# A change to a kernel

A Trainium2 kernel in raw Bass. Each change is traced through the code before it is run; then its result is given, and at the end why.

## The inputs

From the reference program:

~~~python
kernel_name = 'mk_lm_tower_d1_tok_ids1024_r4_e93758'
~~~

The reference program's inputs, by name, type and shape:

~~~text
x: int32 [16, 1024]
L0_tok_weight: float32 [256, 50257]
L0_tok_bias: float32 [256]
L0_attn_w_qkv: float32 [768, 256]
L0_attn_b_qkv: float32 [768]
L0_attn_w_out: float32 [256, 256]
L0_attn_b_out: float32 [256]
L0_ffn_gate_w: float32 [16, 256]
L0_ffn_w1: float32 [16, 256, 512]
L0_ffn_w2: float32 [16, 512, 256]
~~~

## The kernel

This version passes the check below. Parts that the changes do not touch are left out, as marked.

~~~python
from contextlib import ExitStack
import concourse.bass as bass
from concourse import mybir
P = 128
F32 = mybir.dt.float32
F32R = mybir.dt.float32r
BF16 = mybir.dt.bfloat16
I32 = mybir.dt.int32
U32 = mybir.dt.uint32
ALU = mybir.AluOpType
ACT = mybir.ActivationFunctionType
AX = mybir.AxisListType
EPS = 1e-5
HEADS = 16
HD = 16
G = 4
HG = HEADS // G
C = 256
CC = C // P
N = 1024
NT = N // P
E_ = 16
F = 512
FC = F // P
STEPS = 2 * NT * 2
WIN = G * STEPS
LEAD = 42
PAIR = 2
HALF = P // PAIR
# ... lines 30 to 32 left out
K_TERMS = (0, 1, 0)
ROW = C + 2
TE = 5
# ... lines 36 to 38 left out
QK_AT = (0, 32, 64, 100)
# ... lines 40 to 49 left out
STAT1_AT = (22, 23, 32, 33, 34, 35, 36, 37, 38)
# ... lines 51 to 76 left out
SMALL = table_of_small_work()
def small_work(t):
    return SMALL.get(t)
def wait(eng, sem, value):
    if value > 0:
        eng.wait_ge(sem, value)
def attention_and_routing(nc, dram, NB, CAP):
    SLOTS = E_ * CAP
    SB = CAP // TE // P
    ctx = ExitStack()
    with ctx:
        def sb(name, shape, dt=F32):
            return ctx.enter_context(nc.sbuf_tensor(name, shape, dt))
        def sem(name):
            return ctx.enter_context(nc.semaphore(name))
        ident = sb("ident", [P, P])
        before_bf = sb("before_bf", [P, P], BF16)
        ones_bf = sb("ones_bf", [P, P], BF16)
# ... lines 95 to 98 left out
        wqk = sb("wqk", [P, CC, G, P])
        wv = sb("wv", [P, CC, C])
        wo = sb("wo", [P, CC, C])
        gw = sb("gw", [P, CC, 32])
        b_qk = sb("b_qk", [P, G])
# ... lines 104 to 106 left out
        b_tok = sb("b_tok", [P, C])
        tok = sb("tok", [P, NT], I32)
        emb = sb("emb", [P, NT, C])
        stat1 = sb("stat1", [P, NT, 6])
        mv1 = sb("mv1", [P, NT, 2])
        rstd1 = sb("rstd1", [P, NT])
        xn = sb("xn", [P, NT, C])
        xnT = sb("xnT", [P, CC, N])
        qk_full = sb("qk_full", [P, N])
        qk_part = [sb(f"qk_part{i}", [P, N], F32R) for i in range(2)]
        q_stack = [sb(f"q_stack{g}", [P, PAIR * N], F32R) for g in range(G)]
        k_stack = [sb(f"k_stack{g}", [P, PAIR * N], F32R) for g in range(G)]
# ... lines 119 to 121 left out
        max_part = sb("max_part", [P, 2 * PAIR, 2, PAIR * NT], F32R)
        max_rows = sb("max_rows", [2 * HG * NT, P])
        probs = [sb(f"probs{i}", [P, HG, 512]) for i in range(2)]
        oT = sb("oT", [P, 2, 512])
        rsum = sb("rsum", [P, 2, 4 * HG])
        o_n = sb("o_n", [P, NT, C])
        turned = sb("turned", [P, CC, N])
        base = sb("base", [P, NT, C])
        h2 = sb("h2", [P, NT, C])
# ... lines 131 to 133 left out
        xn2 = sb("xn2", [P, NT, ROW])
        gate_t = sb("gate_t", [P, 2 * P])
        gate_e = sb("gate_e", [P, NT, E_])
        gate_p = sb("gate_p", [P, NT, E_])
# ... lines 138 to 142 left out
        hot = [sb(f"hot{k}", [P, NT, E_]) for k in range(2)]
        hot_bf = sb("hot_bf", [P, NT, E_], BF16)
        carry_bf = sb("carry_bf", [P, E_], BF16)
        hot_sum = sb("hot_sum", [P, E_])
        picked = [sb(f"picked{k}", [P, NT, E_]) for k in range(2)]
        rank = sb("rank", [P, NT, 2])
# ... lines 149 to 151 left out
        var1_sb = sb("var1_sb", [P, NT])
        var2_sb = sb("var2_sb", [P, NT])
        s2_ps = ctx.enter_context(nc.psum_tensor("s2_ps", [P, 3, 512], F32))
        s1_ps = ctx.enter_context(nc.psum_tensor("s1_ps", [P, 3, 512], F32))
        o_ps = ctx.enter_context(nc.psum_tensor("o_ps", [P, 512], F32))
        m_ps = ctx.enter_context(nc.psum_tensor("m_ps", [P, 512], F32))
        consts = sem("consts")
# ... lines 159 to 165 stand in the diff
        rstd1_s = sem("rstd1_s")
        xn_s = sem("xn_s")
        x_turn = sem("x_turn")
        xT_s = sem("xT_s")
        qk_s = sem("qk_s")
        qk_fulls = sem("qk_fulls")
        qk_out = sem("qk_out")
        split_s = sem("split_s")
        stack_in = [sem(f"stack_in{g}") for g in range(G)]
# ... lines 175 to 180 left out
        max_turn = sem("max_turn")
        max_rows_s = sem("max_rows_s")
# ... lines 183 to 186 left out
        oT_s = sem("oT_s")
        o_turn = sem("o_turn")
        rsum_s = sem("rsum_s")
        on_s = sem("on_s")
        on_turn = sem("on_turn")
# ... lines 192 to 198 left out
        h2_s = sem("h2_s")
# ... lines 200 to 204 left out
        x2_turn = sem("x2_turn")
        x2T_s = sem("x2T_s")
        gate_mm = sem("gate_mm")
        gate_t_s = sem("gate_t_s")
# ... lines 209 to 221 left out
        BLOCKS = E_ * TE
        CONSTS = 11 + G
        def taken(work, w):
            name, lu, part = work
            u, b = w * G + lu, w + lu // G
            return {
                "o_turn": (on_s, u * 2 + part + 1), "qk": (qk_out, u * 2 + part // 2 + 1), "v": (v_s, u * 2 + part + 1),
                "max_turn": (max_rows_s, u + 1), "on_turn": (onT_s, b * 4 + part + 1), "out": (h2_s, b * NT + part + 1),
                "x_turn": (xT_s, b * 4 + part + 1), "x2_turn": (x2T_s, b * 4 + part + 1), "gate": (gate_s if part else gate_t_s, b + 1),
                "rank": (picked_s, b * 2 + 2),
            }[name]
        def windows(window):
            for w in range(-1, NB + 1):
# ... lines 235 to 240 stand in the diff
                for dst, src in ((wqk, dram["wqk"]), (wv, dram["wv"]), (wo, dram["wo"]), (gw, dram["gw"]), (b_qk, dram["b_qk"]), (b_v, dram["b_v"])):
                    sp.dma_start(dst.ap(), src).then_inc(loads, 16)
                for dst, src in ((b_tok, dram["b_tok"]), (b_o, dram["b_o"])):
                    sp.dma_start(dst[:, :], src.rearrange("(a n) -> a n", a=1).broadcast_to((P, C))).then_inc(loads, 16)
                def window(w, flags):
                    prv, cur, nxt = flags
# ... lines 247 to 253 stand in the diff
                            if at == 0:
                                sp.wait_ge(consts, CONSTS)
                                sp.dma_start(dram["spare"], empty[:, :, 0:C]).then_inc(zeroed, 16)
                            if at % 5 in (1, 3) and at // 5 * 2 + at % 5 // 2 < BLOCKS:
# ... lines 258 to 265 stand in the diff
                                for r in range(PAIR):
# ... lines 267 to 274 stand in the diff
                                sp.dma_start(q_stack[(g + 1) % G][HALF * r + KQ:HALF * r + KS, :].bitcast(F32),
                                             max_rows[32 * r:32 * r + 32, :]).then_inc(max_in[(g + 1) % G], 16)
                        if t == OUT_AT[-1] + 2 and prv:
                            wait(sp, h2_s, w * NT)
                            sp.dma_start(dram["out"][w - 1], h2[:, :, :]).then_inc(h2_st, 16)
                windows(window)
                wait(sp, h2_st, 16 * NB)
            @block.gpsimd
            def _(pool):
                pool.memset(ident[:, :], 0.0).then_inc(consts, 1)
                pool.memset(ones_bf[:, :], 1.0).then_inc(consts, 1)
                pool.memset(minus_half[:, :], -0.5).then_inc(consts, 1)
                pool.memset(empty[:, :, :], 0.0).then_inc(consts, 1)
                pool.memset(carry_bf[:, :], 0.0).then_inc(consts, 1)
                pool.iota(expert_iota[:, :], pattern=[[1, E_]], base=0, channel_multiplier=0,
# ... lines 290 to 292 left out
                pool.memset(max_part[:, :, :, :].bitcast(F32), 0.0).then_inc(consts, 1)
                pool.wait_ge(consts, 8)
                pool.iota(empty[:, :, C], pattern=[[P, SB]], base=NB * N, channel_multiplier=1,
# ... lines 296 to 300 left out
                for g in range(G):
                    pool.memset(v_sb[:, g, :, :, HD:32], 0.0).then_inc(v_init, 1)
# ... lines 303 to 307 left out
                def spread(mv, var, rstd, stat_done, var_done, rstd_done, b):
                    wait(pool, stat_done, b * (2 * NT) + 2 * NT)
                    pool.tensor_scalar(var, mv[:, :, 1], EPS, None, ALU.add).then_inc(var_done, 1)
# ... lines 311 to 313 left out
                def normalise(src, mv, rstd, dst, out_done, n):
                    pool.tensor_scalar(dst[:, n, 0:C], src[:, n, :], mv[:, n, 0:1], rstd[:, n:n + 1],
                                       ALU.subtract, ALU.mult).then_inc(out_done, 1)
                def parts_of_maxima(u):
                    pool.wait_ge(row_max_s, u + 1)
                    wait(pool, max_turn, u)
                    by_row = row_max[:, :].rearrange("p (r j) -> p r j", r=PAIR)
                    pool.tensor_copy(max_part[:, 0:PAIR, 0, :], by_row).then_inc(parts_s, 1)
                    pool.wait_ge(parts_s, u * 2 + 1)
                    pool.tensor_tensor(max_part[:, 0:PAIR, 1, :], by_row, max_part[:, 0:PAIR, 0, :].bitcast(F32), ALU.subtract).then_inc(parts_s, 1)
                def window(w, flags):
                    prv, cur, nxt = flags
                    for t in range(WIN):
                        g, o = t // STEPS, t % STEPS
                        if t - QK_AT[g] in (4, 8) and here(flags, g + 2):
                            half, u = (t - QK_AT[g]) // 4 - 1, w * G + g + 2
                            cols = slice(512 * half, 512 * half + 512)
                            wait(pool, qk_fulls, u * 2 + half + 1)
                            wait(pool, qk_out, u * 2 + half + 1)
                            pool.tensor_tensor(qk_part[1][:, cols], qk_full[:, cols], qk_part[0][:, cols].bitcast(F32), ALU.subtract).then_inc(split_s, 1)
                        if t in GATHER_AT and nxt:
                            n = GATHER_AT.index(t)
                            if n == 0:
# ... lines 337 to 347 stand in the diff
                            wait(pool, base_s, w + 1)
                            pool.tensor_copy(h2[:, :, :], base[:, :, :]).then_inc(held_s, 1)
                        if t == BASE_AT and nxt:
# ... lines 351 to 357 stand in the diff
                            wait(pool, x_turn, (w + 1) * 4)
                            spread(mv1, var1_sb[:, :], rstd1, stats1, var1, rstd1_s, w + 1)
                        if t in LN1_ROWS_AT and nxt and cur:
                            normalise(emb, mv1, rstd1, xn, xn_s, LN1_ROWS_AT.index(t))
                        if t == LN2_AT and prv:
                            wait(pool, x2_turn, (w - 1) * 4)
                            wait(pool, sent, (w - 1) * 16 * 2 * NT)
                            spread(mv2, var2_sb[:, :], rstd2, stats2, var2, rstd2_s, w - 1)
                        if t in LN2_ROWS_AT and prv and cur:
                            normalise(h2, mv2, rstd2, xn2, xn2_s, LN2_ROWS_AT.index(t))
                        if (t + LEAD) % STEPS == 1 and here(flags, (t + LEAD) // STEPS - 1):
                            parts_of_maxima(w * G + (t + LEAD) // STEPS - 1)
                        for k in range(2):
                            n = t - SEND_AT[k]
                            if not prv or not 0 <= n < NT:
# ... lines 373 to 376 left out
                            elif n == 0:
                                wait(pool, sent, (w * 2 - 1) * (16 * NT))
                                pool.tensor_copy(xn2[:, :, C + 1], weight2[:, :, 1]).then_inc(second_s, 1)
                                wait(pool, second_s, w)
                            for n in range(n, n + 1 if t < WIN - 1 else NT):
                                pool.indirect_dma_start(dram["slots"], bass.IndirectOffsetOnAxis(ap=slot_at[:, n, k:k + 1], axis=0),
                                                        xn2[:, n, :], None, bounds_check=SLOTS - 1, oob_is_err=False).then_inc(sent, 16)
# ... lines 384 to 386 left out
                wait(pool, sent, NB * 16 * 2 * NT)
            @block.scalar
            def _(act):
                def empty_small(t, w, flags):
                    work = small_work(t - 1)
                    if work is None or not here(flags, work[1]):
                        return
# ... lines 394 to 399 stand in the diff
                        half = part // 2
# ... lines 401 to 419 stand in the diff
                            "on_turn": (on_turn, onT_s, turned, gate_mm, b),
                            "x2_turn": (x2_turn, x2T_s, turned, out_mm, b * NT + NT),
                        }[name]
# ... lines 423 to 439 stand in the diff
                    for t in range(WIN):
                        g, o = t // STEPS, t % STEPS
                        for at, lu, nh in ((O_AT[0], g, 0), (O_AT[1], g - 1, 1)):
                            if o == at and here(flags, lu):
                                u = w * G + lu
                                act.wait_ge(av_s, u * NT * 2 + nh * NT + NT)
# ... lines 446 to 451 stand in the diff
                                wait(act, av_s, w * (WIN // 2) + t // 2 - 1)
                            for i in range(2):
                                act.wait_ge(s2_s, (w * WIN + t) * 2 + i + 1)
                                act.activation(probs[(t // 2) % 2][:, 2 * hp + i, :], s2_ps[:, ((w * WIN + t) * 2 + i) % RING, :], ACT.Exp,
                                               scale=HD ** -0.5).then_inc(exp_s, 1)
                act.wait_ge(loads, 16 * LOADS)
                windows(window)
            @block.vector
            def _(dve):
                def then(ins, s, value):
                    ins.then_inc(s, 1)
                    dve.wait_ge(s, value)
                def statistics(src, stat, mv, stat_done, b, n):
                    if n < NT:
                        dve.bn_stats(stat[:, n, :], src[:, n, :]).then_inc(stat_done, 1)
                    if n > 0:
                        wait(dve, stat_done, b * (2 * NT) + max(2 * n - 2, 1))
                        dve.bn_aggr(mv[:, n - 1, :], stat[:, n - 1, :]).then_inc(stat_done, 1)
                def normalise(src, mv, rstd, dst, rstd_done, out_done, b):
# ... lines 471 to 474 left out
                def choose_experts(b, at):
# ... lines 476 to 481 left out
                    elif at in (1, 2):
                        wait(dve, route, k + 2)
                        for n in range(4 * at - 4, 4 * at):
                            dve.max(top8[:, n, :], gate_p[:, n, :]).then_inc(route, 1)
                    elif at in (3, 4):
                        wait(dve, route, k + 2 + NT)
                        for n in range(4 * at - 12, 4 * at - 8):
                            dve.max_index(top8_at[:, n, :], top8[:, n, :], gate_p[:, n, :]).then_inc(route, 1)
                    elif at == 5:
                        dve.wait_ge(route, k2)
                        then(dve.tensor_tensor(gsum[:, :], top8[:, :, 0], top8[:, :, 1], ALU.add), route, k2 + 1)
                        then(dve.tensor_scalar(gsum[:, :], gsum[:, :], 1e-6, None, ALU.add), route, k2 + 2)
                        then(dve.reciprocal(gsum[:, :], gsum[:, :]), route, k2 + 3)
                        dve.tensor_tensor(weight2[:, :, :], top8[:, :, 0:2], gsum[:, :].unsqueeze(2).broadcast_to((P, NT, 2)),
                                          ALU.mult).then_inc(route, 1)
                        dve.tensor_copy(sel[:, :, :], top8_at[:, :, 0:2]).then_inc(route, 1)
                    elif at in (6, 7):
                        dve.wait_ge(route, k2 + 5)
                        dve.tensor_tensor(hot[at - 6][:, :, :], expert_iota[:, :].unsqueeze(1).broadcast_to((P, NT, E_)),
                                          sel[:, :, at - 6:at - 5].broadcast_to((P, NT, E_)), ALU.is_equal).then_inc(route, 1)
                    elif at == 8:
# ... lines 503 to 513 stand in the diff
                        dve.wait_ge(picked_s, b * 2 + 2)
                        for i in range(2):
                            dve.tensor_reduce(rank[:, :, i], picked[i][:, :, :], AX.X, ALU.add).then_inc(route2, 1)
                        dve.tensor_reduce(hot_sum[:, :], hot_bf[:, :, :].rearrange("p n e -> p e n"), AX.X, ALU.add).then_inc(route2, 1)
                    elif at == 2:
                        dve.wait_ge(route2, k + 3)
                        dve.tensor_tensor(carry_bf[:, :], carry_bf[:, :], hot_sum[:, :], ALU.add).then_inc(route2, 1)
                        dve.tensor_scalar(valid[:, :, :], rank[:, :, :], float(CAP), None, ALU.is_lt).then_inc(route2, 1)
                        dve.scalar_tensor_tensor(slot[:, :, :], sel[:, :, :], float(CAP), rank[:, :, :], ALU.mult, ALU.add).then_inc(route2, 1)
                    elif at == 3:
                        dve.wait_ge(route2, k + 6)
                        then(dve.scalar_tensor_tensor(slot[:, :, :], slot[:, :, :], float(SLOTS), valid[:, :, :], ALU.subtract, ALU.mult), route2, k + 7)
                        wait(dve, sent, b * 16 * 2 * NT)
                        dve.tensor_scalar(slot_at[:, :, :], slot[:, :, :], float(SLOTS), None, ALU.add).then_inc(slots_s, 1)
                        dve.tensor_copy(xn2[:, :, C], token[:, :]).then_inc(slots_s, 1)
                        dve.tensor_copy(xn2[:, :, C + 1], weight2[:, :, 0]).then_inc(slots_s, 1)
                    elif at == 4:
                        dve.wait_ge(slots_s, b * 3 + 3)
                        dve.tensor_scalar(token[:, :], token[:, :], float(N), None, ALU.add).then_inc(route2, 1)
                        dve.wait_ge(route2, k + 8)
                def empty_small(t, w, flags):
                    work = small_work(t - 1)
                    if work is None or not here(flags, work[1]):
# ... lines 537 to 545 stand in the diff
                            wait(dve, on_turn, b * 4)
                        dst = o_n[:, 4 * part:4 * part + 4, 64 * gb:64 * gb + 64].rearrange("p n (h d) -> p n h d", h=HG)
                        dve.tensor_tensor(dst, heads[:, :, :, 0:HD], sums.unsqueeze(3).broadcast_to((P, 4, HG, HD)), ALU.mult).then_inc(on_s, 1)
# ... lines 549 to 557 stand in the diff
                        g, o = t // STEPS, t % STEPS
                        ahead = t + LEAD
                        lu, step = ahead // STEPS, ahead % STEPS
                        empty_small(t, w, flags)
                        if here(flags, lu):
                            u = w * G + lu
                            for i in range(2):
                                dve.wait_ge(s1_s, u * 64 + step * 2 + i + 1)
                                at = S1_ROWS[i] * (PAIR * NT) + step // 2
                                dve.tensor_reduce(half_max[u % 2][:, at, step % 2:step % 2 + 1], s1_ps[:, (u * SC + step * 2 + i) % RING, :], AX.X, ALU.max).then_inc(s1_max, 1)
                        if step == 0 and here(flags, lu - 1):
                            u = w * G + lu - 1
                            dve.wait_ge(s1_max, (u + 1) * SC)
                            wait(dve, parts_s, u * 2)
                            dve.tensor_reduce(row_max[:, :], half_max[u % 2][:, :, :], AX.X, ALU.max).then_inc(row_max_s, 1)
                        if prv and (t - 3 in OUT_AT or t == OUT_AT[-1] + 4):
                            n = OUT_AT.index(t - 3) if t - 3 in OUT_AT else NT
                            wait(dve, h2_s, (w - 1) * NT + min(n + 1, NT))
                            if n == 0:
# ... lines 577 to 592 stand in the diff
                            normalise(h2, mv2, rstd2, xn2, rstd2_s, xn2_s, w - 1)
                        if GATE_AT[1] + 1 < t <= GATE_AT[1] + 10 and prv:
# ... lines 595 to 603 stand in the diff
                dve.wait_ge(b_mm, 1)
                dve.tensor_tensor(b_o[:, :], m_ps[:, 0:C], b_o[:, :], ALU.add).then_inc(b_o_s, 1)
# ... lines 606 to 630 stand in the diff
                    elif name == "v":
# ... lines 632 to 657 stand in the diff
                        if part == 0:
# ... lines 659 to 684 stand in the diff
                        g, o = t // STEPS, t % STEPS
                        nh, mt, hp = o // 16, (o % 16) // 2, o % 2
                        if here(flags, lu) and step == 0:
                            pe.wait_ge(stack_in[lu % G], (w + lu // G + 1) * 192)
                        if cur and o == 0:
                            pe.wait_ge(max_in[g], (w + 1) * 16 * PAIR)
                        def scores_for_max(i):
                            u, gb, r = w * G + lu, lu % G, S1_ROWS[i]
                            at, pair, n = HALF * r, step // (2 * NT), step // 2 % NT
                            cols = pair * N + step % 2 * 512
                            block = u * SC + 2 * step + i
                            wait(pe, s1_max, block - RING + 1)
                            pe.matmul(s1_ps[:, block % RING, :], q_stack[gb][at:at + KQ, pair * N + n * P:pair * N + n * P + P],
                                      k_stack[gb][at:at + KQ, cols:cols + 512], start=True, stop=True).then_inc(s1_s, 1)
                        def scores_less_max(r):
                            at, cols = HALF * r, hp * N + nh * 512
                            block = (w * WIN + t) * 2 + r
                            wait(pe, exp_s, block - RING + 1)
                            pe.matmul(s2_ps[:, block % RING, :], k_stack[g][at:at + KS, hp * N + mt * P:hp * N + mt * P + P],
                                      q_stack[g][at:at + KS, cols:cols + 512], start=True, stop=True).then_inc(s2_s, 1)
                        if cur:
# ... lines 706 to 709 left out
                        if cur:
                            scores_less_max(1)
                        work = small_work(t // 2 * 2)
                        lp = t // 2 - 1
                        halves = cur and not (work is not None and here(flags, work[1])) and 0 < lp % NT < NT - 1
                        if (t % 2 == 1 or halves) and (cur if lp >= 0 else prv):
                            q = w * (WIN // 2) + lp
                            g, mt = (lp // 16) % G, lp % NT
                            cols = slice(256 * (t % 2), 256 * (t % 2) + 256) if halves else slice(0, 512)
# ... lines 719 to 721 left out
                            if mt == 0:
                                wait(pe, oT_s, w * (2 * G) + lp // NT)
                            for hh in range(HG):
                                last = pe.matmul(o_ps[32 * hh:32 * hh + 32, cols], v_sb[:, g, mt, hh, :], probs[lp % 2][:, hh, cols],
                                                 start=(mt == 0), stop=(mt == NT - 1))
                            if t % 2 == 1:
                                last.then_inc(av_s, 1)
# ... lines 729 to 740 stand in the diff
                    last = pe.matmul(m_ps[:, 0:C], b_v_wide[:, c, :], wo[:, c, :], start=(c == 0), stop=(c == CC - 1))
                last.then_inc(b_mm, 1)
                pe.wait_ge(b_o_s, 1)
                windows(window)
def experts(nc, dram, CAP):
    ST = CAP // TE
    SB = ST // P
    YB = (SB + 1) // 2
    PAIRS = E_ // 2
    NI = E_ * TE
# ... lines 751 to 754 left out
    with ctx:
        def sb(name, shape, dt=F32):
            return ctx.enter_context(nc.sbuf_tensor(name, shape, dt))
        def sem(name):
            return ctx.enter_context(nc.semaphore(name))
        ident = sb("x_ident", [P, P])
        w1_raw = sb("w1_raw", [P, CC, F])
# ... lines 762 to 764 left out
        rows = [sb(f"rows{i}", [P, SB, ROW]) for i in range(2)]
# ... lines 766 to 771 left out
        turn_ps = ctx.enter_context(nc.psum_tensor("turn_ps", [P, CC, 512], F32))
        hid_ps = ctx.enter_context(nc.psum_tensor("hid_ps", [P, FC, 512], F32))
        y_ps = ctx.enter_context(nc.psum_tensor("y_ps", [P, 2, 512], F32))
# ... lines 775 to 793 left out
        with nc.Block() as block:
# ... lines 795 to 896 left out
            def _(pe):
                def turn(i, par, nth):
                    pe.wait_ge(rows_in[par], nth * 16)
                    wait(pe, rowsT_lo, i)
                    for c in range(CC):
                        for n in range(SB):
                            last = pe.transpose(turn_ps[:, c, n * P:(n + 1) * P], rows[par][:, n, c * P:(c + 1) * P], ident[:, :])
                    last.then_inc(turn_mm, 1)
                def first_product(i, par, e_par):
                    pe.wait_ge(rowsT_lo, i + 1)
                    for f in range(FC):
                        wait(pe, gelu_s, (i - 1) * (2 * FC) + 2 * f + 2)
                        terms = [(c, a, b) for c in range(CC) for a, b in PARTS]
                        for c, a, b in terms:
                            last = pe.matmul(hid_ps[:, f, 0:ST], w1[e_par][a][:, c, f * P:(f + 1) * P], rowsT[par][b][:, c, :],
                                             start=((c, a, b) == terms[0]), stop=((c, a, b) == terms[-1]))
                        last.then_inc(hid_mm, 1)
                def second_product(i, par, e_par, w_parts):
                    pe.wait_ge(hid_lo, i * FC + FC)
                    pe.wait_ge(w_lo, w_parts)
                    for q in range(YB):
                        wait(pe, y_s, (i - 1) * YB + q + 1)
                        for n in range(2 * q, min(2 * q + 2, SB)):
                            terms = [(f, a, b) for f in range(FC) for a, b in PARTS]
                            for f, a, b in terms:
                                last = pe.matmul(y_ps[:, q, (n % 2) * C:(n % 2) * C + C], hid[par][a][:, f, n * P:(n + 1) * P],
                                                 w2[e_par][b][:, f, :], start=((f, a, b) == terms[0]), stop=((f, a, b) == terms[-1]))
                        last.then_inc(y_mm, 1)
                def body(j, first, last):
                    for k in range(2 * TE):
# ... lines 927 to 930 left out
                        if not (last and k == 2 * TE - 1):
                            nth = j * TE + (k + 1) // 2 + 1
# ... lines 933 to 939 left out
def lm_tower(nc, a, NB):
    CAP = int(1.25 * NB * N * 2 / E_)
    SLOTS = E_ * CAP
    ST = CAP // TE
# ... lines 944 to 990 left out
~~~

## The check

Each version is built for the chip and then run in the instruction-level simulator with its race detector on. The run must end, and the outputs must be finite and agree with the reference within bounds. A version can fail by a data race, a semaphore race, a deadlock, NaN or inf, wrong values, a read of memory that it has not written, or a refusal by the build. The simulator fills memory that was never written with NaN and refuses most reads of bytes that still belong to an earlier tile. The race detector takes semaphore waits and drains, with what follows from them, as order. Queue order serves between TensorE's matmuls and transposes, except in the row-tile case below; on another engine it does not order a compute instruction's write after an earlier compute instruction's read, whatever the distance. It also counts as data races, when nothing orders them, two engines on one PSUM bank and 32-partition quadrant, reads included; two matmuls from different row tiles of one tiling mode into one bank and quadrant; and two Pool instructions in which different Q7 cores both read or both write the same 16 partitions, the cores being counted from each operand's start partition. A wait on an engine's compute instruction covers its earlier compute instructions. Most reads of SBUF or PSUM bytes last written under another tensor's name are refused, padding included.

## Change 1, to the kernel above

~~~diff
--- before.py
+++ after.py
@@ -159,7 +159,7 @@
         ones_s = sem("ones_s")
         loads = sem("loads")
         tok_in = sem("tok_in")
-        emb_in = sem("emb_in")
+        emb_in = [sem(f"emb_in{n}") for n in range(NT)]
         emb_b = sem("emb_b")
         stats1 = sem("stats1")
         var1 = sem("var1")
@@ -235,6 +235,18 @@
                 window(w, (w >= 1, 0 <= w < NB, w + 1 < NB))
         def here(flags, lu):
             return flags[lu // G + 1]
+        def numbers(w):
+            flags, k, nth = (w >= 1, 0 <= w < NB, w + 1 < NB), -1, {}
+            for t in sorted(SMALL):
+                name, lu, part = SMALL[t]
+                if here(flags, lu):
+                    k += not (name == "qk" and part % 2 == 1)
+                    nth[t] = k
+            return nth
+        ENDS = {w: numbers(w) for w in (-1, NB)}
+        def bank(w, t):
+            k = ENDS[w][t] % 4 if w in ENDS else 0
+            return m_ps[:, :] if k == 0 else s2_ps[:, k - 1, :]
         with nc.Block() as block:
             @block.sync
             def _(sp):
@@ -247,7 +259,8 @@
                     for t in range(WIN):
                         g, o = t // STEPS, t % STEPS
                         if t == 0 and nxt:
-                            wait(sp, emb_in, (w + 1) * 16 * NT)
+                            for n in range(NT):
+                                wait(sp, emb_in[n], (w + 1) * 16)
                             sp.dma_start(tok[:, :], dram["tok"][w + 1]).then_inc(tok_in, 16)
                         if 0 <= w < 2:
                             at = w * WIN + t
@@ -258,8 +271,8 @@
                                 sp.dma_start(dram["slots_t"][at // 5 * 2 + at % 5 // 2], empty[:, :, :]).then_inc(zeroed, 16)
                         if t == QK_AT[g] + 8 and here(flags, g + 2):
                             u, gb, b = w * G + g + 2, (g + 2) % G, w + (g + 2) // G
-                            if w < 0:
-                                sp.wait_ge(ones_s, PAIR * G)
+                            if u < G:
+                                sp.wait_ge(ones_s, PAIR * (u + 1))
                             wait(sp, split_s, u * 2 + 2)
                             wait(sp, s2_s, (u - G + 1) * SC)
                             for n in range(3):
@@ -267,8 +280,9 @@
                                     rows, frm = slice(HALF * r + n * HD, HALF * r + (n + 1) * HD), 32 * r
                                     sp.dma_start(q_stack[gb][rows, :].bitcast(F32),
                                                  qk_part[Q_TERMS[n]][frm:frm + 32, :].bitcast(F32)).then_inc(stack_in[gb], 16)
-                                    sp.dma_start(k_stack[gb][rows, :].bitcast(F32),
-                                                 qk_part[K_TERMS[n]][HALF + frm:HALF + frm + 32, :].bitcast(F32)).then_inc(stack_in[gb], 16)
+                                    if w >= 0:
+                                        sp.dma_start(k_stack[gb][rows, :].bitcast(F32),
+                                                     qk_part[K_TERMS[n]][HALF + frm:HALF + frm + 32, :].bitcast(F32)).then_inc(stack_in[gb], 16)
                         if o == MAX_AT + 1 and here(flags, g + 1):
                             wait(sp, max_rows_s, w * G + g + 2)
                             for r in range(PAIR):
@@ -337,11 +351,12 @@
                                 wait(pool, tok_in, (w + 1) * 16 + 16)
                                 wait(pool, base_s, w + 1)
                             pool.indirect_dma_start(emb[:, n, :], None, dram["table"],
-                                                    bass.IndirectOffsetOnAxis(ap=tok[:, n:n + 1], axis=0)).then_inc(emb_in, 16)
+                                                    bass.IndirectOffsetOnAxis(ap=tok[:, n:n + 1], axis=0)).then_inc(emb_in[n], 16)
                         if t == EMB_AT and nxt and cur:
-                            wait(pool, emb_in, (w + 2) * 16 * NT)
+                            for n in range(NT):
+                                wait(pool, emb_in[n], (w + 2) * 16)
                             pool.tensor_tensor(emb[:, :, :], emb[:, :, :], b_tok[:, :].unsqueeze(1).broadcast_to((P, NT, C)),
-                                               ALU.add).then_inc(emb_b, 1)
+                                               ALU.add).then_inc(emb_b, NT)
                         if t == HOLD_AT and cur:
                             wait(pool, h2_st, w * 16)
                             wait(pool, xn2_s, w * NT)
@@ -351,7 +366,7 @@
                             if w < 0:
                                 pool.wait_ge(b_o_s, 1)
                             wait(pool, held_s, w + 1)
-                            wait(pool, emb_b, w + 2)
+                            wait(pool, emb_b, (w + 2) * NT)
                             pool.tensor_tensor(base[:, :, :], emb[:, :, :], b_o[:, :].unsqueeze(1).broadcast_to((P, NT, C)),
                                                ALU.add).then_inc(base_s, 1)
                         if t == LN1_AT and nxt:
@@ -394,6 +409,7 @@
                     name, lu, part = work
                     u, b, gb = w * G + lu, w + lu // G, lu % G
                     b_before, g_before = w + (lu - 1) // G, (lu - 1) % G
+                    ps = bank(w, t - 1)
                     if name == "qk":
                         if part % 2 == 0:
                             return
@@ -401,19 +417,19 @@
                         cols = slice(512 * half, 512 * half + 512)
                         act.wait_ge(qk_s, u * 2 + half + 1)
                         wait(act, split_s, (u - 1) * 2 + half + 1)
-                        act.activation(qk_full[:, cols], m_ps[:, :], ACT.Identity, bias=b_qk[:, gb:gb + 1]).then_inc(qk_fulls, 1)
+                        act.activation(qk_full[:, cols], ps[:, :], ACT.Identity, bias=b_qk[:, gb:gb + 1]).then_inc(qk_fulls, 1)
                         wait(act, stack_in[g_before], (b_before + 1) * 192)
-                        act.activation(qk_part[0][:, cols], m_ps[:, :], ACT.Identity, bias=b_qk[:, gb:gb + 1]).then_inc(qk_out, 1)
+                        act.activation(qk_part[0][:, cols], ps[:, :], ACT.Identity, bias=b_qk[:, gb:gb + 1]).then_inc(qk_out, 1)
                     elif name == "v":
                         act.wait_ge(v_turn, u * 2 + part + 1)
                         wait(act, av_s, (u + 2 - G) * 2 * NT)
                         act.activation(v_sb[:, gb:gb + 2, 2 * part:2 * part + 2, :, 0:HD].rearrange("p g n h d -> p g (n h) d"),
-                                       m_ps[:, 0:C].rearrange("p (n h g d) -> p g (n h) d", n=2, g=2, h=HG),
+                                       ps[:, 0:C].rearrange("p (n h g d) -> p g (n h) d", n=2, g=2, h=HG),
                                        ACT.Copy).then_inc(v_s, 1)
                     elif name == "max_turn":
                         act.wait_ge(max_turn, u + 1)
                         wait(act, max_in[g_before], (b_before + 1) * 16 * PAIR)
-                        act.activation(max_rows[:, :], m_ps[0:2 * HG * NT, 0:P], ACT.Copy).then_inc(max_rows_s, 1)
+                        act.activation(max_rows[:, :], ps[0:2 * HG * NT, 0:P], ACT.Copy).then_inc(max_rows_s, 1)
                     elif name in ("x_turn", "on_turn", "x2_turn"):
                         came, went, dst, free, n = {
                             "x_turn": (x_turn, xT_s, xnT, v_turn, b * NT),
@@ -423,17 +439,17 @@
                         act.wait_ge(came, b * 4 + part + 1)
                         wait(act, free, n)
                         act.activation(dst[:, :, 2 * P * part:2 * P * part + 2 * P],
-                                       m_ps[:, :].rearrange("p (c n) -> p c n", c=CC), ACT.Copy).then_inc(went, 1)
+                                       ps[:, :].rearrange("p (c n) -> p c n", c=CC), ACT.Copy).then_inc(went, 1)
                     elif name == "gate":
                         if part == 0:
                             act.wait_ge(gate_mm, b + 1)
                             wait(act, gate_turn, b)
-                            act.activation(gate_t[:, :], m_ps[:, 0:2 * P], ACT.Copy).then_inc(gate_t_s, 1)
+                            act.activation(gate_t[:, :], ps[:, 0:2 * P], ACT.Copy).then_inc(gate_t_s, 1)
                         else:
                             act.wait_ge(gate_turn, b + 1)
                             wait(act, route, b * ROUTE1)
                             act.activation(gate_e[:, :, :].rearrange("p (i n) e -> p i n e", n=2),
-                                           m_ps[:, 0:2 * P].rearrange("p (n i e) -> p i n e", n=2, i=4)[:, :, :, 0:E_], ACT.Exp,
+                                           ps[:, 0:2 * P].rearrange("p (n i e) -> p i n e", n=2, i=4)[:, :, :, 0:E_], ACT.Exp,
                                            scale=-1.0).then_inc(gate_s, 1)
                 def window(w, flags):
                     prv, cur, nxt = flags
@@ -446,6 +462,15 @@
                                 wait(act, o_turn, (u - 1) * 2 + nh + 1)
                                 act.activation(oT[:, nh, :], o_ps[:, :], ACT.Copy).then_inc(oT_s, 1)
                         empty_small(t, w, flags)
+                        if w < 0 and t == QK_AT[g] + 8 and here(flags, g + 2):
+                            u = w * G + g + 2
+                            act.wait_ge(ones_s, PAIR * (u + 1))
+                            act.wait_ge(split_s, u * 2 + 2)
+                            for n in range(3):
+                                for r in range(PAIR):
+                                    rows, frm = slice(HALF * r + n * HD, HALF * r + (n + 1) * HD), HALF + 32 * r
+                                    act.dma_start(k_stack[u][rows, :].bitcast(F32),
+                                                  qk_part[K_TERMS[n]][frm:frm + 32, :].bitcast(F32)).then_inc(stack_in[u], 16)
                         if cur:
                             hp = t % 2
                             if hp == 0:
@@ -503,11 +528,11 @@
                         dve.wait_ge(route, k2 + 7)
                         wait(dve, rank_mm, b)
                         dve.tensor_tensor(hot_bf[:, :, :], hot[0][:, :, :], hot[1][:, :, :], ALU.add).then_inc(route, 1)
-                def give_slots(b, at):
+                def give_slots(b, at, ps=None):
                     k = b * ROUTE2
                     if at == 0:
                         dve.wait_ge(rank_mm, b + 1)
-                        ranks = m_ps[:, 0:NT * E_].rearrange("p (n e) -> p n e", n=NT)
+                        ranks = ps[:, 0:NT * E_].rearrange("p (n e) -> p n e", n=NT)
                         for i in range(2):
                             dve.tensor_tensor(picked[i][:, :, :], ranks, hot[i][:, :, :], ALU.mult).then_inc(picked_s, 1)
                     elif at == 1:
@@ -537,9 +562,10 @@
                         return
                     name, lu, part = work
                     u, b, gb = w * G + lu, w + lu // G, lu % G
+                    ps = bank(w, t - 1)
                     if name == "o_turn":
                         dve.wait_ge(o_turn, u * 2 + part + 1)
-                        heads = m_ps[:, :].rearrange("p (n h d) -> p n h d", n=4, h=HG)
+                        heads = ps[:, :].rearrange("p (n h d) -> p n h d", n=4, h=HG)
                         sums = rsum[:, part, :].rearrange("p (n h) -> p n h", n=4)
                         then(dve.reciprocal(sums, heads[:, :, :, HD]), rsum_s, u * 2 + part + 1)
                         if gb == 0:
@@ -549,9 +575,9 @@
                     elif name == "out":
                         dve.wait_ge(out_mm, b * NT + part + 1)
                         dve.wait_ge(held_s, b + 1)
-                        dve.tensor_tensor(h2[:, part, :], m_ps[:, 0:C], h2[:, part, :], ALU.add).then_inc(h2_s, 1)
+                        dve.tensor_tensor(h2[:, part, :], ps[:, 0:C], h2[:, part, :], ALU.add).then_inc(h2_s, 1)
                     elif name == "rank":
-                        give_slots(b, 0)
+                        give_slots(b, 0, ps)
                 def window(w, flags):
                     prv, cur, nxt = flags
                     for t in range(WIN):
@@ -577,16 +603,20 @@
                                 wait(dve, xn2_s, (w - 1) * NT)
                             statistics(h2, stat2, mv2, stats2, w - 1, n)
                         if t == EMB_AT and nxt and not cur:
-                            dve.wait_ge(emb_in, (w + 2) * 16 * NT)
-                            dve.tensor_tensor(emb[:, :, :], emb[:, :, :], b_tok[:, :].unsqueeze(1).broadcast_to((P, NT, C)),
-                                              ALU.add).then_inc(emb_b, 1)
-                        if t in STAT1_AT and nxt:
-                            dve.wait_ge(emb_b, w + 2)
+                            for n in range(NT):
+                                dve.wait_ge(emb_in[n], 16)
+                                then(dve.tensor_tensor(emb[:, n, :], emb[:, n, :], b_tok[:, :], ALU.add), emb_b, n + 1)
+                                statistics(emb, stat1, mv1, stats1, 0, n)
+                            statistics(emb, stat1, mv1, stats1, 0, NT)
+                        if t in STAT1_AT and nxt and cur:
+                            dve.wait_ge(emb_b, (w + 2) * NT)
                             if t == STAT1_AT[0]:
                                 wait(dve, xn_s, (w + 1) * NT)
                             statistics(emb, stat1, mv1, stats1, w + 1, STAT1_AT.index(t))
                         if not cur and nxt and t == LN1_AT:
                             normalise(emb, mv1, rstd1, xn, rstd1_s, xn_s, w + 1)
+                            for n in range(1, G):
+                                ones(n)
                         if not cur and prv and t == LN2_AT:
                             dve.wait_ge(x2_turn, (w - 1) * 4)
                             dve.wait_ge(sent, (w - 1) * (16 * 2 * NT))
@@ -595,9 +625,10 @@
                             choose_experts(w - 1, t - GATE_AT[1] - 2)
                         if RANK_AT + 1 < t <= RANK_AT + 5 and prv:
                             give_slots(w - 1, t - RANK_AT - 1)
-                for g in range(G):
+                def ones(g):
                     for r in range(PAIR):
                         dve.memset(k_stack[g][HALF * r + 32:HALF * r + HALF, :].bitcast(F32), -1.0).then_inc(ones_s, 1)
+                ones(0)
                 dve.wait_ge(consts, CONSTS)
                 dve.wait_ge(loads, 16 * LOADS)
                 dve.tensor_copy(b_v_wide[:, :, :], b_v[:, :].unsqueeze(2).broadcast_to((P, CC, P))).then_inc(b_wide_s, 1)
@@ -606,25 +637,25 @@
                 windows(window)
             @block.tensor
             def _(pe):
-                def turn4(src, part, done):
+                def turn4(ps, src, part, done):
                     for c in range(CC):
                         for n in range(2):
-                            last = pe.transpose(m_ps[:, (2 * c + n) * P:(2 * c + n + 1) * P],
+                            last = pe.transpose(ps[:, (2 * c + n) * P:(2 * c + n + 1) * P],
                                                 src[:, 2 * part + n, c * P:(c + 1) * P], ident[:, :])
                     last.then_inc(done, 1)
-                def do_small(work, w):
+                def do_small(work, w, ps):
                     name, lu, part = work
                     u, b, gb = w * G + lu, w + lu // G, lu % G
                     if name == "o_turn":
                         pe.wait_ge(oT_s, u * 2 + part + 1)
                         for n in range(4):
-                            last = pe.transpose(m_ps[:, n * P:(n + 1) * P], oT[:, part, n * P:(n + 1) * P], ident[:, :])
+                            last = pe.transpose(ps[:, n * P:(n + 1) * P], oT[:, part, n * P:(n + 1) * P], ident[:, :])
                         last.then_inc(o_turn, 1)
                     elif name == "qk":
                         half, c = part // 2, part % 2
                         if c == 0:
                             pe.wait_ge(xT_s, b * 4 + 2 * half + 2)
-                        last = pe.matmul(m_ps[:, :], wqk[:, c, gb, :], xnT[:, c, 512 * half:512 * half + 512],
+                        last = pe.matmul(ps[:, :], wqk[:, c, gb, :], xnT[:, c, 512 * half:512 * half + 512],
                                          start=(c == 0), stop=(c == CC - 1))
                         if c == CC - 1:
                             last.then_inc(qk_s, 1)
@@ -632,26 +663,26 @@
                         for n in range(2):
                             at = P * (2 * part + n)
                             for c in range(CC):
-                                last = pe.matmul(m_ps[:, P * n:P * n + P], xnT[:, c, at:at + P], wv[:, c, 64 * gb:64 * gb + P],
+                                last = pe.matmul(ps[:, P * n:P * n + P], xnT[:, c, at:at + P], wv[:, c, 64 * gb:64 * gb + P],
                                                  start=(c == 0), stop=(c == CC - 1))
                         last.then_inc(v_turn, 1)
                     elif name == "max_turn":
                         pe.wait_ge(parts_s, u * 2 + 2)
-                        pe.transpose(m_ps[:, 0:P], max_part[:, :, :, :].rearrange("p r a n -> p (r a n)").bitcast(F32),
+                        pe.transpose(ps[:, 0:P], max_part[:, :, :, :].rearrange("p r a n -> p (r a n)").bitcast(F32),
                                      ident[:, :]).then_inc(max_turn, 1)
                     elif name == "on_turn":
                         pe.wait_ge(on_s, b * G * 2 + G * 2)
-                        turn4(o_n, part, on_turn)
+                        turn4(ps, o_n, part, on_turn)
                     elif name == "x_turn":
                         pe.wait_ge(xn_s, b * NT + 2 * part + 2)
-                        turn4(xn, part, x_turn)
+                        turn4(ps, xn, part, x_turn)
                     elif name == "x2_turn":
                         pe.wait_ge(xn2_s, b * NT + 2 * part + 2)
-                        turn4(xn2, part, x2_turn)
+                        turn4(ps, xn2, part, x2_turn)
                     elif name == "out":
                         pe.wait_ge(onT_s, b * 4 + part // 2 + 1)
                         for c in range(CC):
-                            last = pe.matmul(m_ps[:, 0:C], turned[:, c, part * P:part * P + P], wo[:, c, :],
+                            last = pe.matmul(ps[:, 0:C], turned[:, c, part * P:part * P + P], wo[:, c, :],
                                              start=(c == 0), stop=(c == CC - 1))
                         last.then_inc(out_mm, 1)
                     elif name == "gate":
@@ -659,26 +690,30 @@
                             pe.wait_ge(x2T_s, b * 4 + 4)
                             for c in range(CC):
                                 for i in range(4):
-                                    last = pe.matmul(m_ps[32 * i:32 * i + 32, 0:2 * P], gw[:, c, :], turned[:, c, 2 * P * i:2 * P * i + 2 * P],
+                                    last = pe.matmul(ps[32 * i:32 * i + 32, 0:2 * P], gw[:, c, :], turned[:, c, 2 * P * i:2 * P * i + 2 * P],
                                                      start=(c == 0), stop=(c == CC - 1))
                             last.then_inc(gate_mm, 1)
                         else:
                             pe.wait_ge(gate_t_s, b + 1)
                             for n in range(2):
-                                last = pe.transpose(m_ps[:, n * P:(n + 1) * P], gate_t[:, n * P:(n + 1) * P], ident[:, :])
+                                last = pe.transpose(ps[:, n * P:(n + 1) * P], gate_t[:, n * P:(n + 1) * P], ident[:, :])
                             last.then_inc(gate_turn, 1)
                     elif name == "rank":
                         pe.wait_ge(route, b * ROUTE1 + ROUTE1)
                         wait(pe, route2, b * ROUTE2)
                         flat = hot_bf[:, :, :].rearrange("p n e -> p (n e)")
-                        pe.matmul(m_ps[:, 0:NT * E_], before_bf[:, :], flat, start=True, stop=False)
+                        pe.matmul(ps[:, 0:NT * E_], before_bf[:, :], flat, start=True, stop=False)
                         for n in range(1, NT):
-                            pe.matmul(m_ps[:, n * E_:NT * E_], ones_bf[:, :], flat[:, 0:(NT - n) * E_], start=False, stop=False)
-                        pe.matmul(m_ps[:, 0:NT * E_], ones_bf[:, :], carry_bf[:, :].unsqueeze(1).broadcast_to((P, NT, E_)),
+                            pe.matmul(ps[:, n * E_:NT * E_], ones_bf[:, :], flat[:, 0:(NT - n) * E_], start=False, stop=False)
+                        pe.matmul(ps[:, 0:NT * E_], ones_bf[:, :], carry_bf[:, :].unsqueeze(1).broadcast_to((P, NT, E_)),
                                   start=False, stop=True).then_inc(rank_mm, 1)
                 def window(w, flags):
                     prv, cur, nxt = flags
-                    before = ("max_turn", 0, 0) if cur else ("o_turn", -1, 0) if prv else None
+                    before = ("max_turn", 0, 0) if cur else ("rank", -2 * G, 0) if prv else None
+                    users = {}
+                    if w == 0:
+                        for work in last_four:
+                            wait(pe, *taken(work, -1))
                     for t in range(WIN):
                         ahead = t + LEAD
                         lu, step = ahead // STEPS, ahead % STEPS
@@ -729,12 +764,22 @@
                         work = small_work(t)
                         if work is not None and here(flags, work[1]):
                             held = work[0] == "qk" and work[2] % 2 == 1
-                            if before is not None and not held:
+                            if w in ENDS:
+                                k = ENDS[w][t]
+                                if k >= 4 and not held:
+                                    wait(pe, *taken(users[k - 4], w))
+                                elif k == 0 and before is not None:
+                                    wait(pe, *taken(before, w))
+                                users[k] = work
+                                last_four[k % 4] = work
+                            elif not held:
                                 wait(pe, *taken(before, w))
-                            do_small(work, w)
-                            before = work
+                                before = work
+                            else:
+                                before = work
+                            do_small(work, w, bank(w, t))
+                last_four = [None] * 4
                 pe.wait_ge(consts, CONSTS)
-                pe.wait_ge(ones_s, PAIR * G)
                 pe.wait_ge(loads, 16 * LOADS)
                 pe.wait_ge(b_wide_s, 1)
                 for c in range(CC):
~~~

### Trace

1. Diff in order. `emb_in` becomes eight semaphores. `numbers`, `ENDS` and `bank` map small works of windows -1 and NB onto `m_ps` and `s2_ps` banks 0 to 2. SP waits each `emb_in[n]`, waits `ones_s` by `u`, and issues K DMAs only for `w >= 0`. Pool gathers onto `emb_in[n]` and raises `emb_b` by NT. ACT reads `ps`, and issues K DMAs at w = -1. DVE reads `ps`, does token add and statistics per row tile at w = -1, and delays `ones(1..3)`. PE takes `ps`, drops its `ones_s` wait, keeps `users` and `last_four`, and for w = NB starts `before` at `("rank", -2 * G, 0)` instead of `("o_turn", -1, 0)`.

2. `emb_in`: each `emb_in[n]` gets 16 per window. DVE waits 16 at w = -1; Pool waits `(w + 2) * 16`, which is 32 at w = 0; SP waits `(w + 1) * 16` before replacing `tok`, so 16 at w = 0. Each value is the full count of its gathers. Closed.

3. `emb_b`: DVE raises it 1 to 8 at w = -1, and Pool adds 8 at w = 0, reaching 16. `BASE_AT` waits 8, then 16; statistics at w = 0 wait 16. Is an increment of 8 on a Pool instruction accepted? The Trainium skill's overview says compute semaphores increment by 1, without a refusal quoted; this leaves a small doubt.

4. Statistics at w = -1: n=0 raises `stats1` to 1; n=1 raises it to 2, waits 1 and aggregates tile 0 to 3; n=2 raises it to 4, waits 2. The last call waits 14 and reaches 16, as before. Each `bn_stats` follows the `then` wait on its add, so same-engine visibility is kept.

5. K DMAs: at w = -1 the guard leaves g = 2, 3, so u = 0, 1. SP posts 6 DMAs and ACT 6, which is 12 * 16 = 192 on `stack_in[u]`. PE waits 192 and the `qk_part[0]` overwrite waits 192, so the intermediate sums do not matter. ACT waits `split_s >= u * 2 + 2`, which needs Pool, which needs `qk_out`. Does ACT block before producing it? Pool's halves stand at offsets 4 and 8 and ACT empties before its DMA at offset 8. The exact slots of `qk` are in the omitted table; the spacing fits, and nothing printed makes a cycle.

6. `ones`: ACT and SP wait 2 for u = 0, 4 for u = 1; SP waits 6 and 8 for u = 2, 3 at w = 0. DMA rows 32 to 47 of each half overlap the memset and come after it. PE lost its own wait, but `stack_in` is reached only through DMAs issued after that wait, which covers the constant rows.

7. Banks at w = -1: k=0 uses `m_ps`, k=1 to 3 use `s2_ps` banks 0 to 2, and k=4 waits `taken(users[0], -1)`. At w = 0 PE waits all of `last_four` before its first `s2_ps` write, so all four final readers are covered. A held `qk` part keeps its partner's k. The setup read of `m_ps` by DVE is covered by `b_o_s`.

8. Banks 1 to 3 at w = NB have no wait for the last `Exp` reads of `s2_ps`. The first work there is `o_turn(-1, 1)`, since every other work of the last batch depends on it. It needs `oT` half 1, and ACT copies that after `av_s` includes the AV product at t = 1. That product consumes the last probabilities; its exact wait is omitted, but the `s2_ps` reads precede them. This reading gives no fault.

9. `m_ps` at k = 0, w = NB: who read it last? Window NB-1 has no `lu >= 4` works. Its late candidates are `o_turn(3, 0)` and `rank(-4, 0)`, both read by DVE. The old wait evaluates to `on_s >= (4NB - 1) * 2 + 1`. The new one has b = NB - 2, thus `picked_s >= 2NB - 2`.

10. Which is later? The table is omitted, but the old code constrains it. The next PE writer is `o_turn(-1, 1)`, whose own wait is `oT_s`, raised by ACT. ACT's copy there waits for `av_s` and PE's `o_turn`, neither ordered after DVE reading `m_ps`. After the final small work of NB-1, PE does no max scores, because t + LEAD leads to `lu >= 4`; its other printed waits concern `exp_s` and `oT_s`, both from ACT. So the old `on_s` wait was the only visible DVE order.

11. If `rank` were last, the old `on_s` wait, met by an earlier DVE instruction, would leave DVE's `picked` reads unordered against PE's write, and the earlier version could not pass. Therefore `o_turn(3, 0)` follows `rank`. AV of nh = 0 for g = 3 ends near t = 113, so that turn sits late in the window, consistently.

12. The new wait then names an earlier DVE instruction. DVE's `reciprocal(sums, heads[:, :, :, HD])` and the `tensor_tensor` raising `on_s` read `m_ps`, while PE's `pe.transpose(ps[:, n * P:(n + 1) * P], oT[...])` writes it, with nothing between. The PSUM page of the Trainium skill says such access by two engines to one bank and quadrant needs a semaphore guard.

13. Weighing: deadlock and refusal are small possibilities from omitted slots and the increment of 8. The strongest finding is the changed first guard of window NB, which rests on inference about the omitted table order. A data race on `m_ps` is forecast at the start of the last window.

Verdict before the run: it fails with a data race (chance of passing: 39 in 100).

### Result

The version failed with a data race.

~~~text
PsumBankConflict: PSUM bank conflict (core 0): PE WRITE(m_ps) and the earlier DVE READ(m_ps) both use PSUM bank 7, partitions 0-31, and nothing orders them: the earlier instruction is DVE instruction #5641 and engine PE is only synchronized with DVE instructions through #5628.
Prior Instruction I-26837 : DVE TensorTensor wait:S[rsum_s]>=127 out=[dt.float32@o_n_set+192:[[2048, 128], [256, 4], [1, 64]]] in=[dt.float32@m_ps_set:[[512, 128], [32, 16], [1, 16]], dt.float32@rsum_set:[[32, 128], [1, 16], [0, 16]]] op=AluOpType.mult  update:S[on_s]++1
Current Instruction I-53333 :  PE Matmult wait:S[oT_s]>=128 out=[dt.float32@m_ps_set:[[512, 128], [1, 128]]] in=[dt.float32@ident_set:[[128, 128], [1, 128]], dt.float32@oT_set+512:[[1024, 128], [1, 128]]] start_tensor_calc=True stop_tensor_calc=True is_transpose=True tile_size=(128, 128) tile_position=(0, 0) 
~~~

## Trying a fix

Steps 9 to 12 found this. The DVE `mult` waits `rsum_s` 127, so it serves `o_turn` of unit 63, part 0; PE's transpose waits `oT_s` 128. The guard from `("rank", -2 * G, 0)` stops short. The repair must wait `on_s` 127, which `("o_turn", -1, 0)` gives.

~~~diff
--- before.py
+++ after.py
@@ -710,5 +710,5 @@
                 def window(w, flags):
                     prv, cur, nxt = flags
-                    before = ("max_turn", 0, 0) if cur else ("rank", -2 * G, 0) if prv else None
+                    before = ("max_turn", 0, 0) if cur else ("o_turn", -1, 0) if prv else None
                     users = {}
                     if w == 0:
~~~

At w = 16 the first transpose then waits `on_s` for (16 * 4 - 1) * 2 + 1 = 127, the very instruction the message names, and its producer needs only the earlier part 0 turn, so no cycle arises. Later works wait by `users[k - 4]`, and the `oT_s` wait covers the last `Exp` reads of `s2_ps`. The remaining risk is a second fault in the last window that this one hid, which seems small. Chance of passing: 93 in 100.

The patched version passed the check.

The run confirms that the restored seed orders the reader before PE's write and that this fault hid no second one that the check finds; the patched version was not run on a chip. The patch cures the fault: the wait meets the last reader exactly. It takes back only the seed, while the bank rotation, the split `emb_in` and the ACT K DMAs remain.

## Why change 1 failed

The rule stands in the check's text and in the PSUM page of the Trainium skill: the accesses of two engines to one bank and quadrant need an order between them, here by a semaphore wait or what follows from one. Before the change the seed `("o_turn", -1, 0)` gave that order at the window boundary. On a chip an overlap would raise `PSUM_COLLISION` and corrupt data, and the overwrite could also spoil `o_n`; whether the timing ever meets was not run.

The trace in hindsight. The decision fell in steps 9 to 12, and those steps hold. Steps 9 and 11 inferred the order of works from the left-out table; the message confirms that the `o_turn` read follows the DVE instruction that PE had seen. Step 5 left the `qk` slots open and step 3 the increment of 8 on `emb_b`; the patched version keeps both and passed, so build and simulator accept them, which settles nothing for a chip. Step 8 leaned on an omitted AV wait. It did not need to: ACT's copy into `oT` in the last window stands after every `Exp` of the window before, and a wait on an engine's compute instruction covers its earlier compute instructions.

To carry over. When a change rewrites the seed of a bank-reuse guard at a window boundary, evaluate the semaphore and value it yields, and match them to the last reader of that bank in the previous window; a wait met by an earlier instruction of the same reader engine does not cover it.
